# A change to a kernel

A Trainium2 kernel in raw Bass for eight cores. Each change is traced through the code before it is run; then its result is given, and at the end why.

## The inputs

From the reference program:

~~~python
kernel_name = 'mk_prb_d1_jaxref_1024_598236'
def setup_inputs(seed: int = 0):
    np.random.seed(seed)
    _w = jnp.asarray
    def _L0_attn_setup():
        import jax, jax.numpy as jnp
        import numpy as np
        D = 1024
        key = jax.random.key(seed)
        ks = jax.random.split(key, 7)
        s = D ** (-0.5)
        return {'x': jax.random.normal(ks[0], (8, 2048, D), dtype=jnp.float32), 'Wq': jax.random.normal(ks[1], (D, D), dtype=jnp.float32) * s, 'bq': jax.random.normal(ks[2], (D,), dtype=jnp.float32) * 0.01, 'Wk': jax.random.normal(ks[3], (D, D), dtype=jnp.float32) * s, 'bk': jax.random.normal(ks[4], (D,), dtype=jnp.float32) * 0.01, 'Wv': jax.random.normal(ks[5], (D, D), dtype=jnp.float32) * s, 'bv': jax.random.normal(ks[6], (D,), dtype=jnp.float32) * 0.01}
    _L0_attn_in = _L0_attn_setup()
    def _L0_ffn_setup():
        import jax, jax.numpy as jnp
        import numpy as np
        B, S, H, E = (2, 8192, 1024, 8)
        SCALE = 0.5
        key = jax.random.key(seed)
        k1, k2 = jax.random.split(key)
        x = jax.random.normal(k1, (B, S, H), dtype=jnp.float32)
        gate_w = jax.random.normal(k2, (E, H), dtype=jnp.float32) * 0.02
        coeff = SCALE * (1.0 + 0.05 * jnp.arange(E, dtype=jnp.float32))
        expert_w = coeff[:, None, None] * jnp.eye(H, dtype=jnp.float32)
        return {'x': x, 'gate_w': gate_w, 'expert_w': expert_w}
    _L0_ffn_in = _L0_ffn_setup()
    _d = {
        "L0_attn_x": _L0_attn_in["x"],
        "L0_attn_Wq": _L0_attn_in["Wq"],
        "L0_attn_bq": _L0_attn_in["bq"],
        "L0_attn_Wk": _L0_attn_in["Wk"],
        "L0_attn_bk": _L0_attn_in["bk"],
        "L0_attn_Wv": _L0_attn_in["Wv"],
        "L0_attn_bv": _L0_attn_in["bv"],
        "L0_ffn_gate_w": _L0_ffn_in["gate_w"],
        "L0_ffn_expert_w": _L0_ffn_in["expert_w"],
    }
    _x0 = _d["L0_attn_x"]
    _d["L0_attn_x"] = jax.random.normal(jax.random.fold_in(jax.random.key(seed), 1), (8, 4096, 1024), dtype=_x0.dtype)
    del _x0
    return _d
~~~

## The kernel

This version passes the check below. Parts that the changes do not touch are left out, as marked.

~~~python
import contextlib
import numpy as np
import ml_dtypes
import concourse.bass as bass
import concourse.mybir as mybir
from concourse.bass_utils import run_bass_kernel_spmd
F32 = mybir.dt.float32
BF16 = mybir.dt.bfloat16
U32 = mybir.dt.uint32
U8 = mybir.dt.uint8
Act = mybir.ActivationFunctionType
Alu = mybir.AluOpType
AX = mybir.AxisListType.X
S = 4096
D = 1024
E = 8
NT = S // 128
NB = S // 256
NP = 16 * NB
LEAD = 20
NX = 39
C0 = 144
G0 = -6
R0 = 134
CST = [1e-5, 0.0]
def half(n):
    return 2 * C0 + (11 * n) // 2
def units_before(c):
    return min(5 * NT, max(0, (c - G0) * 7 // 6))
T_AT = {half(n): n for n in range(NX)}
H0_AT = {half(n) + 2: n for n in range(NX)}
H1_AT = {half(n) + 4: n for n in range(NX)}
BASE_AT = {c + 1: u // 5 for c in range(G0, NP)
           for u in range(units_before(c), units_before(c + 1)) if u % 5 == 4}
LAST = max(NP, half(NX - 1) // 2 + 6)
def sub_step(b, k):
    return 16 * b + (-3, -2, -1)[k] if k < 3 else 16 * b + 2 * k - 5
SUB_AT = {sub_step(b, k): 8 * b + k for b in range(NB) for k in range(8)}
def build_nc():
    nc = bass.Bass("TRN2", target_bir_lowering=False, dynamic_dma_scratch_size=4096)
    def ext(name, shape, dt=F32):
        return nc.dram_tensor(name, shape, dt, kind="ExternalInput").ap()
    x_h = ext("x", [S, D])
    wq_h = ext("wq", [D, D])
    wk_h = ext("wk", [D, D])
    wv_h = ext("wvT", [D, D])
    ew_h = ext("ewp", [E * 256, 4096])
    gw_h = ext("gwb", [128, E * D])
    bqc_h = ext("bqc", [128, 8])
    bkc_h = ext("bkc", [128, 8])
    bvb_h = ext("bvb", [128, D])
    cst_h = ext("cst", [128, 8])
    idm_h = ext("idm", [128, 128])
    idmb_h = ext("idmb", [128, 128], BF16)
    rc_h = ext("rc", [128, 288])
    tri_h = ext("tri", [128, 256], BF16)
    zb_h = ext("zb", [128, D], BF16)
    zf_h = ext("zf", [128, D])
    out_h = nc.dram_tensor("out", [S + 128, D], F32, kind="ExternalOutput").ap()
    s_Q = nc.dram_tensor("s_Q", [NB, 128, 2048], BF16, kind="Internal").ap()
    s_xnb = nc.dram_tensor("s_xnb", [S + 128, D], BF16, kind="Internal").ap()
    s_W = nc.dram_tensor("s_W", [E * 256, 4096], BF16, kind="Internal").ap()
    base = 4224
    RB = base + 131072
    def at(name, shape, dt, off):
        return nc.alloc_sbuf_tensor_at(name, shape, dt, offset=off)
    V = at("V", [128, NT * D], BF16, base)
    xnT = at("xnT", [128, NT * D], BF16, base + 65536)
    ring = at("ring", [128, LEAD * 512], F32, RB)
    Qb = at("Qb", [128, 2 * 2048], BF16, RB + 40960)
    run = at("run", [128, 512], F32, RB + 49152)
    acc = at("acc", [128, 512], F32, RB + 51200)
    stag = at("stag", [128, 2 * D], F32, RB + 53248)
    ZB = RB + 61440
# ... lines 75 to 92 left out
    ohr = at("ohr", [128, 256], BF16, ZB + 2944)
    cpr = at("cpr", [128, 512], F32, ZB + 3456)
    Fr = at("Fr", [128, 256], F32, ZB + 5504)
    exr = at("exr", [128, 256], F32, ZB + 6528)
    r8 = at("r8", [128, 40], F32, ZB + 7552)
    cmr = at("cmr", [128, 256], F32, ZB + 7712)
    ofr = at("ofr", [128, 256], F32, ZB + 8736)
    posr = at("posr", [128, 32], F32, ZB + 9760)
    ttr = at("ttr", [128, 32], F32, ZB + 9888)
    rr = at("rr", [128, 32], F32, ZB + 10016)
    t39 = at("t39", [128, 4 * 39 + 4], F32, ZB + 10144)
    T1r = at("T1r", [128, 32 * 39], BF16, ZB + 10784)
    Bvr = at("Bvr", [128, 32 * 78], BF16, ZB + 13280)
    Ar = at("Ar", [128, 32 * 128], BF16, ZB + 18272)
    We = at("We", [128, 8 * D], BF16, ZB)
    xg = at("xg", [128, 2 * D], BF16, ZB + 16384)
    xgT = at("xgT", [128, D], BF16, ZB + 20480)
    ye = at("ye", [128, D], F32, ZB + 22528)
    SB = ZB + 28672
    ident = at("ident", [128, 128], F32, SB)
    identb = at("identb", [128, 128], BF16, SB + 512)
    logit = at("logit", [128, 256], F32, SB + 768)
    mv = at("mv", [128, 64], F32, SB + 1792)
    cq = at("cq", [128, 32], F32, SB + 1792)
# ... lines 117 to 119 left out
    rs1 = at("rs1", [128, 32], F32, SB + 2432)
    perm = at("perm", [128, 39], U32, SB + 2048)
    widx = at("widx", [128, 78], U32, SB + 2208)
    cst = at("cst_s", [128, 8], F32, SB + 2560)
    vb = at("vb", [128, 9], F32, SB + 2592)
    bqc = at("bqc_s", [128, 8], F32, SB + 2656)
    bkc = at("bkc_s", [128, 8], F32, SB + 2688)
# ... lines 127 to 129 left out
    linv = at("linv", [128, 2], F32, SB + 2816)
# ... lines 131 to 138 left out
    EPS, ZERO = cst[:, 0:1], cst[:, 1:2]
    nc.const_aps.register(F32, 0.0, ZERO)
    nc.const_aps.register(F32, 1e-5, EPS)
    def slot(j):
        o = 512 * (j % LEAD)
        return ring[:, o:o + 512]
    def ptile(c, t, q):
        o = 1024 * (c % LEAD) + 256 * t + 128 * q
        return ringP[:, o:o + 128]
    with contextlib.ExitStack() as es:
        def sem(name):
            return es.enter_context(nc.semaphore(name))
        pO = [es.enter_context(nc.psum_tensor(f"pO{q}", [128, D], F32)) for q in range(2)]
        pS = es.enter_context(nc.psum_tensor("pS", [128, D], F32))
        pM = es.enter_context(nc.psum_tensor("pM", [128, 512], F32))
        pE = es.enter_context(nc.psum_tensor("pE", [128, 512], F32))
        pMb = pM[:].bitcast(BF16)
        pEb = pE[:].bitcast(BF16)
        ld_c = sem("ld_c")
        ld_id = sem("ld_id")
        ld_bv = sem("ld_bv")
        ld_z = sem("ld_z")
        ld_x = [sem(f"ld_x{p}") for p in range(6)]
        ld_wv = [sem(f"ld_wv{p}") for p in range(8)]
        ld_wqk = sem("ld_wqk")
        v_pre = sem("v_pre")
        v_stat = sem("v_stat")
        a_rstd = sem("a_rstd")
        p_nmr = sem("p_nmr")
        a_xnb = sem("a_xnb")
        st_xnb = [sem(f"st_xnb{p}") for p in range(5)]
        t_tp = sem("t_tp")
# ... lines 171 to 180 left out
        a_Q = sem("a_Q")
# ... lines 182 to 201 left out
        a_P = sem("a_P")
        t_PV = sem("t_PV")
        p_add = sem("p_add")
        p_sum = sem("p_sum")
        p_fold = sem("p_fold")
        t_l = sem("t_l")
        v_l = sem("v_l")
        a_O = sem("a_O")
        v_O = sem("v_O")
        st_out = sem("st_out")
        cw = sem("cw")
        ld_rc = sem("ld_rc")
        v_oh = sem("v_oh")
        t_cnt = sem("t_cnt")
        v_inv = sem("v_inv")
        t_inv = sem("t_inv")
        v_perm = sem("v_perm")
        ld_w = [sem(f"ld_w{h}") for h in range(2)]
        ld_xg = [sem(f"ld_xg{p}") for p in range(2)]
        t_xT = sem("t_xT")
        a_xT = sem("a_xT")
        t_H = sem("t_H")
        a_y = sem("a_y")
        st_y = sem("st_y")
        blk = es.enter_context(nc.Block("main"))
        @blk.sync
        def _(sy):
            def load_x(i):
                p = i % 6
                sy.dma_start(xin[:, p * D:(p + 1) * D],
                             x_h[i * 128:(i + 1) * 128, :]).then_inc(ld_x[p], 16)
            for i in range(3):
                load_x(i)
            sy.dma_start(bvb[:], bvb_h).then_inc(ld_bv, 16)
            for i in range(3, 6):
                load_x(i)
            for i in range(NT):
                sy.wait_ge(a_xnb, i + 1)
                if i + 6 < NT:
                    load_x(i + 6)
                p = i % 5
                sy.dma_start(s_xnb[i * 128:(i + 1) * 128, :],
                             xnb[:, p * D:(p + 1) * D]).then_inc(st_xnb[p], 16)
            sy.wait_ge(v_V, NT)
            sy.wait_ge(t_uB, 1)
            for p in range(5):
                sy.wait_ge(st_xnb[p], 16 * ((NT + 4 - p) // 5))
            for k, e in ((3, 0), (1, 1), (2, 2)):
                sy.dma_start(G1[:, k * D:(k + 1) * D],
                             gw_h[:, e * D:(e + 1) * D]).then_inc(ld_g1, 16)
            for i in range(NT):
                p = i % 3
                if i >= 3:
                    sy.wait_ge(v_pd, i - 2)
                sy.dma_start(px1[:, p * D:(p + 1) * D],
                             x_h[i * 128:(i + 1) * 128, :]).then_inc(ld_px[p], 16)
            sy.dma_start(s_xnb[S:S + 128, :], zb_h).then_inc(ld_z, 16)
            sy.dma_start(out_h[S:S + 128, :], zf_h).then_inc(ld_z, 16)
            sy.wait_ge(v_pd, NT)
            sy.dma_start(px[:, D:2 * D], gw_h[:, 0:D]).then_inc(ld_g2, 16)
            for k in range(5):
                sy.dma_start(G2[:, k * D:(k + 1) * D],
                             gw_h[:, (k + 3) * D:(k + 4) * D]).then_inc(ld_g2, 16)
            def load_rx(i):
                p = i % 2
                if i >= 2:
                    sy.wait_ge(st_base[p], 16 * (i // 2))
                sy.dma_start(px[:, p * D:(p + 1) * D],
                             x_h[i * 128:(i + 1) * 128, :]).then_inc(ld_rx[p], 16)
            load_rx(0)
            sy.wait_ge(v_g2, 1)
            load_rx(1)
            for i in range(NT):
                p = i % 2
                sy.wait_ge(a_base, i + 1)
                sy.dma_start(out_h[i * 128:(i + 1) * 128, :],
                             px[:, p * D:(p + 1) * D]).then_inc(st_base[p], 16)
                if i + 2 < NT:
                    load_rx(i + 2)
            sy.wait_ge(v_rd, NT)
            sy.dma_start(rc[:], rc_h).then_inc(ld_rc, 16)
            sy.dma_start(tri[:], tri_h).then_inc(ld_rc, 16)
            sy.wait_ge(ld_z, 32)
        @blk.gpsimd
        def _(g):
            def load_wqk(n):
                wt, wh = (Wq, wq_h) if n < 8 else (Wk, wk_h)
                k = n % 8
                g.dma_start(wt[:, k * D:(k + 1) * D],
                            wh[k * 128:(k + 1) * 128, :]).then_inc(ld_wqk, 16)
            g.wait_ge(ld_x[0], 16)
            for k in range(8):
                g.dma_start(Wv[:, k * D:(k + 1) * D],
                            wv_h[k * 128:(k + 1) * 128, :]).then_inc(ld_wv[k], 16)
            for k in range(NT // 2):
                g.wait_ge(a_rstd, k + 1)
                g.tensor_tensor(nmr[:, 2 * k:2 * k + 2], nmean[:, 2 * k:2 * k + 2],
                                rstd[:, 2 * k:2 * k + 2], op=Alu.mult).then_inc(p_nmr, 1)
                if k == 1:
                    load_wqk(15)
                if k >= 1:
                    load_wqk(k - 1)
            g.tensor_scalar(rs1[:], rstd[:], 1.0, 1.0, op0=Alu.mult,
                            op1=Alu.add).then_inc(p_rs1, 1)
            def cast_w(n):
                r = slice(64 * n, 64 * n + 64)
                g.dma_start(s_W[r, :].rearrange("r (k f) -> (r k) f", f=D),
                            ew_h[r, :].rearrange("r (k f) -> (r k) f", f=D)
                            ).then_inc(cw, 16)
            adds = 0
            def psum(G):
# ... lines 313 to 316 left out
                if G % 8 == 0:
                    if G >= 8:
                        g.wait_ge(t_l, G // 8)
                    g.tensor_tensor(acc[:], P0, P1, op=Alu.add).then_inc(p_sum, 1)
                else:
                    g.wait_ge(p_sum, G)
                    g.tensor_tensor(acc[:], acc[:], P0, op=Alu.add).then_inc(p_add, 1)
                    adds += 1
                    g.wait_ge(p_add, adds)
                    g.tensor_tensor(acc[:], acc[:], P1, op=Alu.add).then_inc(p_sum, 1)
                if G % 8 == 7:
                    g.wait_ge(p_sum, G + 1)
                    g.tensor_tensor(acc[:, 0:256], acc[:, 0:256], acc[:, 256:512],
                                    op=Alu.add).then_inc(p_fold, 1)
            added = 0
            scattered = 0
            def add_out(b, q):
                g.wait_ge(st_y, 16 * scattered) if scattered else None
                src = stag[:, q * D:(q + 1) * D]
                i = 2 * b + q
                g.dma_start(out_h[i * 128:(i + 1) * 128, :], src,
                            accum_op=Alu.add).then_inc(st_out, 16)
            def gather_w(n, h):
                if n >= 1:
                    g.wait_ge(t_H, 2 * (n - 1) + h + 1)
                g.indirect_dma_start(
                    We[:, h * 4096:(h + 1) * 4096], None,
                    s_W, bass.IndirectOffsetOnAxis(widx[:, 2 * n + h:2 * n + h + 1], 0)
                ).then_inc(ld_w[h], 16)
            def gather_x(n):
                if n >= 2:
                    g.wait_ge(t_xT, n - 1)
                g.indirect_dma_start(
                    xg[:, (n % 2) * D:(n % 2 + 1) * D], None,
                    s_xnb, bass.IndirectOffsetOnAxis(perm[:, n:n + 1], 0)
                ).then_inc(ld_xg[n % 2], 16)
            for c in range(-LEAD, LAST + 1):
                G = (c + 3) // 2
                if c % 2 == 1 and 0 <= G < 8 * NB and G % 8 > 1:
                    psum(G)
                if c % 16 == 15 and 0 <= (c + 1) // 2 < 8 * NB:
                    psum((c + 1) // 2)
                if c % 16 == 0 and 0 <= c < NP:
                    psum(c // 2 + 1)
                n = (c - G0) // 4
                if (c - G0) % 4 == 0 and 0 <= n < 32:
                    cast_w(n)
                if c == R0 + 8:
# ... lines 365 to 367 left out
                    g.wait_ge(ld_z, 32)
                    gather_x(0)
                    g.wait_ge(v_perm, 2)
                    g.wait_ge(cw, 16 * 32)
                    gather_w(0, 0)
                    gather_w(0, 1)
                    gather_x(1)
                    for p in range(2):
                        g.wait_ge(st_base[p], 16 * 16)
                for h in (2 * c - 2, 2 * c - 1):
                    if h in T_AT and T_AT[h] + 2 < NX:
                        gather_x(T_AT[h] + 2)
                    if h in H0_AT and H0_AT[h] + 1 < NX:
                        gather_w(H0_AT[h] + 1, 0)
                    if h in H1_AT:
                        n = H1_AT[h]
                        if n + 1 < NX:
                            gather_w(n + 1, 1)
                        g.wait_ge(a_y, 2 * n + 2)
                        g.wait_ge(st_out, 16 * added)
                        g.indirect_dma_start(
                            out_h, bass.IndirectOffsetOnAxis(perm[:, n:n + 1], 0),
                            ye[:], None, compute_op=Alu.add).then_inc(st_y, 16)
                        scattered += 1
                if c % 16 == 0 and 16 <= c <= NP:
                    b = c // 16 - 1
                    for p in range(2):
                        g.wait_ge(st_base[p], 16 * (b + 1))
                    g.wait_ge(a_O, b + 1)
                    add_out(b, 0)
                    g.wait_ge(v_O, b + 1)
                    add_out(b, 1)
                    added += 2
            g.wait_ge(st_out, 32 * NB)
            g.wait_ge(st_y, 16 * NX)
        @blk.vector
        def _(v):
            v.memset(one_f[:], 1.0)
            v.memset(logit[:], 0.0)
            def stat(k):
                for a in range(2):
                    i = 2 * k + a
                    p = i % 6
                    v.wait_ge(ld_x[p], 16 * (i // 6 + 1))
                    if i >= 4:
                        v.drain()
                    for h in range(2):
                        o = (i % 4) * 12 + 6 * h
                        v.bn_stats(st6[:, o:o + 6],
                                   xin[:, p * D + h * 512:p * D + (h + 1) * 512])
                v.drain()
                for a in range(2):
                    i = 2 * k + a
                    o = (i % 4) * 12
                    v.bn_aggr(mv[:, 2 * i:2 * i + 2], st6[:, o:o + 12])
                v.drain()
                mvk = mv[:, 4 * k:4 * k + 4].rearrange("p (i m) -> p i m", m=2)
                v.tensor_scalar(nmean[:, 2 * k:2 * k + 2], mvk[:, :, 0], -1.0, None,
                                op0=Alu.mult).then_inc(v_stat, 1)
            for k in range(3):
                stat(k)
            v.wait_ge(ld_c, 64)
            v.tensor_copy(bqb[:], bqc[:])
            v.tensor_copy(bkB[:].rearrange("p (c m) -> p c m", c=8),
                          bkc[:].unsqueeze(2).to_broadcast([128, 8, 128])).then_inc(v_pre, 1)
            v.wait_ge(ld_bv, 16)
            pV = [pO[0], pO[1], pS]
            for i in range(NT):
                v.wait_ge(t_V, i + 1)
                v.tensor_tensor(V[:, i * D:(i + 1) * D], pV[i % 3][:], bvb[:],
                                op=Alu.add).then_inc(v_V, 1)
                if i % 2 == 0 and i + 7 < NT:
                    stat((i + 6) // 2)
            v.wait_ge(t_uB, 1)
# ... lines 442 to 447 left out
            def unit(xt, row, i, out):
                v.drain()
                v.scalar_tensor_tensor(dump[:], xt, nmean[:, i:i + 1], row,
                                       op0=Alu.add, op1=Alu.mult, accum_out=out)
# ... lines 452 to 467 left out
            def diff2():
                v.wait_ge(ld_g2, 96)
                for k in range(5):
                    op = v.tensor_tensor(G2[:, k * D:(k + 1) * D], G2[:, k * D:(k + 1) * D],
                                         px[:, D:2 * D], op=Alu.subtract)
                op.then_inc(v_g2, 1)
            def unit2(u):
                i, r = divmod(u, 5)
                p = i % 2
                if r == 0:
                    v.wait_ge(ld_rx[p], 16 * (i // 2 + 1))
                unit(px[:, p * D:(p + 1) * D], G2[:, r * D:(r + 1) * D], i,
                     logit[:, 8 * i + 3 + r:8 * i + 4 + r])
                if r == 4:
                    v.drain()
                    v.sem_inc(v_rd, 1)
            def runmax(j):
# ... lines 485 to 492 left out
                else:
                    v.drain()
                    v.tensor_tensor(run[:], run[:], ps, op=Alu.max).then_inc(v_max, 1)
                if k == 15:
                    v.drain()
                    v.tensor_tensor(run[:, 0:256], run[:, 0:256], run[:, 256:512],
                                    op=Alu.max).then_inc(v_fold, 1)
            def rowmax(b):
                v.wait_ge(t_mT, b + 1)
                v.tensor_reduce(mx[:], pM[:, 0:256].rearrange("p (q k) -> p q k", q=2),
                                axis=AX, op=Alu.max)
                v.drain()
                v.tensor_tensor(mx[:], mx[:], cq[:, 2 * b:2 * b + 2], op=Alu.add)
                v.drain()
                v.tensor_tensor(mx[:], mx[:], cq[:, 2 * b:2 * b + 2],
                                op=Alu.subtract).then_inc(v_mx, 1)
            def sub(G):
                if G % 8 == 0:
                    v.wait_ge(t_mB, G // 8 + 1)
                o = 512 * ((2 * G) % LEAD)
                s4 = ring[:, o:o + 1024].rearrange("p (t q) -> p t q", t=4)
                v.tensor_tensor(s4, s4, pM[:, 256:512].unsqueeze(1).to_broadcast([128, 4, 256]),
                                op=Alu.subtract).then_inc(v_sub, 1)
# ... lines 516 to 530 left out
            def mid(ap, n):
                return ap.unsqueeze(1).to_broadcast([128, n, ap.shape[1]])
            def last(ap, n):
                return ap.unsqueeze(2).to_broadcast([128, ap.shape[1], n])
            def route(k):
# ... lines 536 to 593 left out
                if k == 7:
# ... lines 595 to 609 left out
                    v.drain()
                    v.tensor_reduce(et, ge, axis=AX, op=Alu.add)
                    v.drain()
                    v.tensor_scalar(et, et, 7.0, 256.0, op0=Alu.min, op1=Alu.mult)
                    v.drain()
                    w3 = widx[:].rearrange("p (t h) -> p t h", h=2)
                    v.tensor_scalar(w3[:, :, 0], et, P2, None, op0=Alu.add)
                    v.tensor_scalar(w3[:, :, 1], et, P2, 1.0, op0=Alu.add, op1=Alu.add)
                    v.drain()
                    v.sem_inc(v_perm, 1)
            for c in range(-LEAD, LAST + 1):
                if c % 16 == 14 and 0 <= c < NP:
                    v.wait_ge(t_l, c // 16 + 1)
                    v.reciprocal(linv[:], pM[:, 0:2]).then_inc(v_l, 1)
                if c % 16 == 15 and 0 <= c < NP:
                    b = c // 16
                    v.wait_ge(t_PV, c + 1)
                    if b >= 1:
                        v.wait_ge(st_out, 32 * b)
                    v.drain()
                    v.tensor_scalar(stag[:, D:2 * D], pO[1][:], linv[:, 1:2], None,
                                    op0=Alu.mult).then_inc(v_O, 1)
                first = c in SUB_AT and SUB_AT[c] % 8 == 0
                if c in SUB_AT and not first:
                    sub(SUB_AT[c])
                if c + LEAD < NP:
                    runmax(c + LEAD)
                if c == G0 - 2:
                    diff2()
                for u in range(units_before(c), units_before(c + 1)):
                    unit2(u)
                if 0 <= c - R0 < 8:
                    route(c - R0)
                if (c + 4) % 16 == 0 and 0 <= (c + 4) // 16 < NB:
                    rowmax((c + 4) // 16)
                if first:
                    sub(SUB_AT[c])
        @blk.scalar
        def _(a):
            a.dma_start(identb[:], idmb_h).then_inc(ld_c, 16)
            a.dma_start(cst[:], cst_h).then_inc(ld_c, 16)
            a.dma_start(bqc[:], bqc_h).then_inc(ld_c, 16)
            a.dma_start(bkc[:], bkc_h).then_inc(ld_c, 16)
            a.dma_start(ident[:], idm_h).then_inc(ld_id, 16)
            a.wait_ge(ld_c, 64)
            def small(k):
                a.wait_ge(v_stat, k + 1)
                mvk = mv[:, 4 * k:4 * k + 4].rearrange("p (i m) -> p i m", m=2)
                if k:
                    a.drain()
                a.activation(lnv[:], mvk[:, :, 1], Act.Ln, bias=EPS, scale=1.0)
                a.drain()
                a.activation(rstd[:, 2 * k:2 * k + 2], lnv[:], Act.Exp, bias=ZERO,
                             scale=-0.5).then_inc(a_rstd, 1)
            def norm(i):
                if i % 2 == 0:
                    a.wait_ge(p_nmr, i // 2 + 1)
                if i >= 5:
                    a.wait_ge(t_tp, i - 4)
                    a.wait_ge(st_xnb[i % 5], 16 * (i // 5))
                a.activation(xnb[:, (i % 5) * D:(i % 5 + 1) * D],
                             xin[:, (i % 6) * D:(i % 6 + 1) * D], Act.Identity,
                             bias=nmr[:, i:i + 1], scale=rstd[:, i:i + 1]
                             ).then_inc(a_xnb, 1)
# ... lines 674 to 679 left out
            for i in range(NT):
                a.wait_ge(t_tp, i + 1)
                a.copy(xnT[:, i * D:(i + 1) * D], tpb[i % 2][:]).then_inc(a_xnT, 1)
                if i % 2 == 0 and 2 + i // 2 < NT // 2:
                    small(2 + i // 2)
# ... lines 685 to 687 left out
            for c in range(8):
                a.wait_ge(t_M, c + 1)
                a.copy(Mt[:, c * D:(c + 1) * D], pX[c % 3][:]).then_inc(a_M, 1)
            bank = [pO[0][:, 0:512], pO[0][:, 512:D], pO[1][:, 0:512], pO[1][:, 512:D],
                    pS[:, 0:512], pS[:, 512:D]]
            a.wait_ge(v_vb, 1)
            for k in range(64):
# ... lines 695 to 703 left out
                a.activation(dst, bank[k % 6].rearrange("p (a q) -> p a q", a=2),
                             Act.Identity, bias=vb[:, j:j + 1], scale=1.0).then_inc(a_Q, 1)
                if j == 7 and gq >= 1:
                    a.wait_ge(a_Q, k + 1)
                    for h in range(2):
                        a.dma_start(s_Q[2 * gq + h],
# ... lines 710 to 713 left out
            def evict_x(n):
                a.wait_ge(t_xT, n + 1)
                if n >= 1:
                    a.wait_ge(t_H, 2 * n)
                a.copy(xgT[:], pEb[:]).then_inc(a_xT, 1)
            def evict_y(n, h):
                a.wait_ge(t_H, 2 * n + h + 1)
                if n >= 1 and h == 0:
                    a.wait_ge(st_y, 16 * n)
                a.copy(ye[:, h * 512:(h + 1) * 512], pE[:]).then_inc(a_y, 1)
            def evict_job(h):
                if h in T_AT:
                    evict_x(T_AT[h])
                if h in H0_AT:
                    evict_y(H0_AT[h], 0)
                if h in H1_AT:
                    evict_y(H1_AT[h], 1)
            for c in range(-LEAD, LAST + 1):
                if c % 16 == 15 and 0 <= c < NP:
                    b = c // 16
                    a.wait_ge(v_l, b + 1)
                    a.wait_ge(t_PV, c + 1)
                    if b >= 1:
                        a.wait_ge(st_out, 32 * b)
                    a.activation(stag[:, 0:D], pO[0][:], Act.Copy, bias=0.0,
                                 scale=linv[:, 0:1]).then_inc(a_O, 1)
                evict_job(2 * c)
                j = c + LEAD
                if j < NP:
                    a.wait_ge(t_S, j + 1)
                    if c >= 0:
                        a.wait_ge(p_sum, c // 2 + 1)
                    if j == 8:
                        a.wait_ge(st_Q[1], 32 * 4)
                        a.wait_ge(st_Q[0], 32 * 3)
                    a.copy(slot(j), pS[:, (j % 2) * 512:(j % 2 + 1) * 512]).then_inc(a_S, 1)
                    if j % 16 == 15 and j // 16 + 2 < NB:
                        b = j // 16 + 2
                        a.dma_start(Qb[:, (b % 2) * 2048:(b % 2 + 1) * 2048],
                                    s_Q[b]).then_inc(ld_Qb[b % 2], 16)
                if c - 1 in SUB_AT:
                    G = SUB_AT[c - 1]
                    a.wait_ge(v_sub, G + 1)
                    o = 512 * ((2 * G) % LEAD)
                    src = ring[:, o:o + 1024].rearrange("p (a s) -> p a s", a=2)
                    dst = ringP[:, 2 * o:2 * o + 2048].rearrange(
                        "p (a s) -> p a s", a=2)[:, :, 0:512]
                    a.activation(dst, src, Act.Exp, bias=ZERO,
                                 scale=1.0 / 32.0).then_inc(a_P, 1)
                evict_job(2 * c + 1)
                if c in BASE_AT:
                    i = BASE_AT[c]
                    a.wait_ge(v_rd, i + 1)
                    xp = px[:, (i % 2) * D:(i % 2 + 1) * D]
                    a.activation(xp, xp, Act.Identity, bias=nmr[:, i:i + 1],
                                 scale=rs1[:, i:i + 1]).then_inc(a_base, 1)
        @blk.tensor
        def _(t):
            t.wait_ge(ld_c, 64)
            tpb = [pMb, pEb]
            def turn(i):
                t.wait_ge(a_xnb, i + 1)
                if i >= 2:
                    t.wait_ge(a_xnT, i - 1)
                for dc in range(8):
                    tr = t.transpose(tpb[i % 2][:, dc * 128:(dc + 1) * 128],
                                     xnb[:, (i % 5) * D + dc * 128:
                                         (i % 5) * D + (dc + 1) * 128], identb[:])
                tr.then_inc(t_tp, 1)
            pX = [pO[0], pO[1], pS]
            def vmm(i, dc):
                for h in range(2):
                    mm = t.matmul(pX[i % 3][:, h * 512:(h + 1) * 512], xnT4[:, i, dc, :],
                                  Wv[:, dc * D + h * 512:dc * D + (h + 1) * 512],
                                  start=(dc == 0), stop=(dc == 7))
                return mm
# ... lines 790 to 792 left out
            for dc in range(8):
                t.wait_ge(ld_wv[dc], 16)
                for i in range(3):
                    mm = vmm(i, dc)
# ... lines 797 to 841 left out
            for k in range(64):
                gq, j = divmod(k, 8)
                if k >= 6:
                    t.wait_ge(a_Q, k - 5)
                for dc in range(8):
                    mm = t.matmul(bank[k % 6], Mt[:, dc * D + j * 128:dc * D + (j + 1) * 128],
# ... lines 848 to 850 left out
            def scores(j):
                b, k = divmod(j, 16)
                if j == 0:
                    t.wait_ge(a_Q, 60)
                if j >= 2:
                    t.wait_ge(v_max, j - 1)
                if k == 0 and b >= 2:
                    t.wait_ge(ld_Qb[b % 2], 16 * (b // 2))
                for kt in range(2):
                    o = (j % 2) * 512 + kt * 256
                    for dc in range(8):
                        mm = t.matmul(pS[:, o:o + 256], xnT4[:, 2 * k + kt, dc, :],
                                      Qb4[:, b % 2, dc, :], start=(dc == 0), stop=(dc == 7))
                mm.then_inc(t_S, 1)
            def pv(c):
                b, k = divmod(c, 16)
                if k % 2 == 0:
                    t.wait_ge(a_P, c // 2 + 1)
                if k == 0:
                    t.wait_ge(a_O, b) if b else t.wait_ge(a_Q, 64)
                    t.wait_ge(v_O, b) if b else None
                for kt in range(2):
                    for q in range(2):
                        for h in range(2):
                            mm = t.matmul(pO[q][:, h * 512:(h + 1) * 512], ptile(c, kt, q),
                                          V3[:, 2 * k + kt, h * 512:(h + 1) * 512],
                                          start=(k + kt == 0), stop=(k == 15 and kt == 1))
                mm.then_inc(t_PV, 1)
            def turn_xg(n):
                t.wait_ge(ld_xg[n % 2], 16 * (n // 2 + 1))
                t.wait_ge(a_y, 2 * n) if n else t.wait_ge(v_perm, 1)
                for dc in range(8):
                    tr = t.transpose(pEb[:, dc * 128:(dc + 1) * 128],
                                     xg[:, (n % 2) * D + dc * 128:
                                        (n % 2) * D + (dc + 1) * 128], identb[:])
                tr.then_inc(t_xT, 1)
            def expert(n, h):
                t.wait_ge(ld_w[h], 16 * (n + 1))
                t.wait_ge(a_xT, n + 1) if h == 0 else t.wait_ge(a_y, 2 * n + 1)
                for dc in range(8):
                    mm = t.matmul(pE[:], xgT[:, dc * 128:(dc + 1) * 128],
                                  We[:, h * 4096 + dc * 512:h * 4096 + (dc + 1) * 512],
                                  start=(dc == 0), stop=(dc == 7))
                mm.then_inc(t_H, 1)
            def job(h):
                if h in T_AT:
                    turn_xg(T_AT[h])
                if h in H0_AT:
                    expert(H0_AT[h], 0)
                if h in H1_AT:
                    expert(H1_AT[h], 1)
            for c in range(-LEAD, LAST + 1):
                if 0 <= c < NP:
                    pv(c)
                job(2 * c)
                if c + LEAD < NP:
                    scores(c + LEAD)
                b = (c + 4) // 16
                if (c + 4) % 16 == 0 and 0 <= b < NB:
                    t.wait_ge(v_fold, b + 1)
                    if b == 0:
                        t.wait_ge(ld_id, 16)
                        t.wait_ge(v_vb, 1)
                    else:
                        t.wait_ge(v_sub, 8 * b)
                    if b >= 2:
                        t.wait_ge(v_l, b - 1)
                    for q in range(2):
                        tr = t.transpose(pM[:, q * 128:(q + 1) * 128],
                                         run[:, q * 128:(q + 1) * 128], ident[:])
                    tr.then_inc(t_mT, 1)
                b = (c + 3) // 16
                if (c + 3) % 16 == 0 and 0 <= b < NB:
                    t.wait_ge(v_mx, b + 1)
                if (c + 3) % 16 == 0 and b >= 1:
                    t.wait_ge(p_fold, b)
                    for q in range(2):
# ... lines 928 to 949 left out
def _host_inputs(inputs):
    f32 = np.float32
    bf = ml_dtypes.bfloat16
    def arr(n):
        return np.asarray(inputs[n], f32)
# ... lines 955 to 966 left out
    tri = np.zeros((128, 256), f32)
    tri[:, 0:128] = p[:, None] < p[None, :]
    tri[:, 128:256] = 1.0
    ewp = ew.reshape(E, 2, 512, 8, 128).transpose(0, 4, 1, 3, 2).reshape(E * 256, 4096)
    return {
        "wq": np.ascontiguousarray(arr("L0_attn_Wq")),
        "wk": np.ascontiguousarray(arr("L0_attn_Wk")),
        "wvT": np.ascontiguousarray(arr("L0_attn_Wv").T),
        "ewp": np.ascontiguousarray(ewp),
        "gwb": np.ascontiguousarray(np.broadcast_to(
            arr("L0_ffn_gate_w").reshape(1, E * D), (128, E * D))),
        "bqc": np.ascontiguousarray(arr("L0_attn_bq").reshape(8, 128).T),
        "bkc": np.ascontiguousarray(arr("L0_attn_bk").reshape(8, 128).T),
        "bvb": np.ascontiguousarray(np.broadcast_to(arr("L0_attn_bv"), (128, D))),
        "cst": np.ascontiguousarray(np.broadcast_to(
            np.array(CST + [0.0] * 6, f32), (128, 8))),
        "idm": np.eye(128, dtype=f32),
        "idmb": np.eye(128, dtype=bf),
        "rc": rc,
        "tri": tri.astype(bf),
        "zb": np.zeros((128, D), bf),
        "zf": np.zeros((128, D), f32),
    }
_NC_CACHE = {}
# ... lines 991 to 1003 left out
    if S not in _NC_CACHE:
# ... lines 1005 to 1009 left out
~~~

## The check

Each version is built for the chip and then run in the instruction-level simulator with its race detector on. The run must end, and the outputs must be finite and agree with the reference within bounds. A version can fail by a data race, a semaphore race, a deadlock, NaN or inf, wrong values, a read of memory that it has not written, or a refusal by the build. The simulator fills memory that was never written with NaN and refuses most reads of bytes that still belong to an earlier tile.

## Change 1, to the kernel above

~~~diff
--- before.py
+++ after.py
@@ -19,14 +19,13 @@
 NP = 16 * NB
 LEAD = 20
 NX = 39
-C0 = 144
+C0 = 127
 G0 = -6
-R0 = 134
-CST = [1e-5, 0.0]
+R0 = 117
 def half(n):
-    return 2 * C0 + (11 * n) // 2
+    return 2 * C0 + 6 * n
 def units_before(c):
-    return min(5 * NT, max(0, (c - G0) * 7 // 6))
+    return min(5 * NT, max(0, (c - G0) * 4 // 3))
 T_AT = {half(n): n for n in range(NX)}
 H0_AT = {half(n) + 2: n for n in range(NX)}
 H1_AT = {half(n) + 4: n for n in range(NX)}
@@ -49,7 +48,6 @@
     bqc_h = ext("bqc", [128, 8])
     bkc_h = ext("bkc", [128, 8])
     bvb_h = ext("bvb", [128, D])
-    cst_h = ext("cst", [128, 8])
     idm_h = ext("idm", [128, 128])
     idmb_h = ext("idmb", [128, 128], BF16)
     rc_h = ext("rc", [128, 288])
@@ -105,9 +103,9 @@
     Bvr = at("Bvr", [128, 32 * 78], BF16, ZB + 13280)
     Ar = at("Ar", [128, 32 * 128], BF16, ZB + 18272)
     We = at("We", [128, 8 * D], BF16, ZB)
-    xg = at("xg", [128, 2 * D], BF16, ZB + 16384)
-    xgT = at("xgT", [128, D], BF16, ZB + 20480)
-    ye = at("ye", [128, D], F32, ZB + 22528)
+    xg = at("xg", [128, D], BF16, ZB + 16384)
+    xgT = at("xgT", [128, D], BF16, ZB + 18432)
+    ye = at("ye", [128, 2 * D], F32, ZB + 20480)
     SB = ZB + 28672
     ident = at("ident", [128, 128], F32, SB)
     identb = at("identb", [128, 128], BF16, SB + 512)
@@ -161,6 +159,7 @@
         ld_x = [sem(f"ld_x{p}") for p in range(6)]
         ld_wv = [sem(f"ld_wv{p}") for p in range(8)]
         ld_wqk = sem("ld_wqk")
+        v_cst = sem("v_cst")
         v_pre = sem("v_pre")
         v_stat = sem("v_stat")
         a_rstd = sem("a_rstd")
@@ -207,7 +206,6 @@
         t_l = sem("t_l")
         v_l = sem("v_l")
         a_O = sem("a_O")
-        v_O = sem("v_O")
         st_out = sem("st_out")
         cw = sem("cw")
         ld_rc = sem("ld_rc")
@@ -217,12 +215,12 @@
         t_inv = sem("t_inv")
         v_perm = sem("v_perm")
         ld_w = [sem(f"ld_w{h}") for h in range(2)]
-        ld_xg = [sem(f"ld_xg{p}") for p in range(2)]
+        ld_xg = sem("ld_xg")
         t_xT = sem("t_xT")
         a_xT = sem("a_xT")
         t_H = sem("t_H")
         a_y = sem("a_y")
-        st_y = sem("st_y")
+        st_y = [sem(f"st_y{p}") for p in range(2)]
         blk = es.enter_context(nc.Block("main"))
         @blk.sync
         def _(sy):
@@ -230,11 +228,18 @@
                 p = i % 6
                 sy.dma_start(xin[:, p * D:(p + 1) * D],
                              x_h[i * 128:(i + 1) * 128, :]).then_inc(ld_x[p], 16)
-            for i in range(3):
-                load_x(i)
+            load_x(0)
+            sy.dma_start(identb[:], idmb_h).then_inc(ld_id, 16)
+            load_x(1)
+            load_x(2)
+            sy.wait_ge(ld_wv[4], 16)
+            load_x(3)
             sy.dma_start(bvb[:], bvb_h).then_inc(ld_bv, 16)
-            for i in range(3, 6):
-                load_x(i)
+            load_x(4)
+            load_x(5)
+            sy.dma_start(bqc[:], bqc_h).then_inc(ld_c, 16)
+            sy.dma_start(bkc[:], bkc_h).then_inc(ld_c, 16)
+            sy.dma_start(ident[:], idm_h).then_inc(ld_c, 16)
             for i in range(NT):
                 sy.wait_ge(a_xnb, i + 1)
                 if i + 6 < NT:
@@ -330,11 +335,15 @@
                                     op=Alu.add).then_inc(p_fold, 1)
             added = 0
             scattered = 0
+            def all_scattered():
+                if scattered >= 1:
+                    g.wait_ge(st_y[0], 16 * ((scattered + 1) // 2))
+                if scattered >= 2:
+                    g.wait_ge(st_y[1], 16 * (scattered // 2))
             def add_out(b, q):
-                g.wait_ge(st_y, 16 * scattered) if scattered else None
-                src = stag[:, q * D:(q + 1) * D]
                 i = 2 * b + q
-                g.dma_start(out_h[i * 128:(i + 1) * 128, :], src,
+                g.wait_ge(a_O, i + 1)
+                g.dma_start(out_h[i * 128:(i + 1) * 128, :], stag[:, q * D:(q + 1) * D],
                             accum_op=Alu.add).then_inc(st_out, 16)
             def gather_w(n, h):
                 if n >= 1:
@@ -344,12 +353,19 @@
                     s_W, bass.IndirectOffsetOnAxis(widx[:, 2 * n + h:2 * n + h + 1], 0)
                 ).then_inc(ld_w[h], 16)
             def gather_x(n):
-                if n >= 2:
-                    g.wait_ge(t_xT, n - 1)
+                if n >= 1:
+                    g.wait_ge(t_xT, n)
                 g.indirect_dma_start(
-                    xg[:, (n % 2) * D:(n % 2 + 1) * D], None,
-                    s_xnb, bass.IndirectOffsetOnAxis(perm[:, n:n + 1], 0)
-                ).then_inc(ld_xg[n % 2], 16)
+                    xg[:], None, s_xnb, bass.IndirectOffsetOnAxis(perm[:, n:n + 1], 0)
+                ).then_inc(ld_xg, 16)
+            def scatter_y(n):
+                g.wait_ge(a_y, 2 * n + 2)
+                g.wait_ge(st_out, 16 * added)
+                all_scattered()
+                g.indirect_dma_start(
+                    out_h, bass.IndirectOffsetOnAxis(perm[:, n:n + 1], 0),
+                    ye[:, (n % 2) * D:(n % 2 + 1) * D], None,
+                    compute_op=Alu.add).then_inc(st_y[n % 2], 16)
             for c in range(-LEAD, LAST + 1):
                 G = (c + 3) // 2
                 if c % 2 == 1 and 0 <= G < 8 * NB and G % 8 > 1:
@@ -371,37 +387,34 @@
                     g.wait_ge(cw, 16 * 32)
                     gather_w(0, 0)
                     gather_w(0, 1)
-                    gather_x(1)
                     for p in range(2):
                         g.wait_ge(st_base[p], 16 * 16)
-                for h in (2 * c - 2, 2 * c - 1):
-                    if h in T_AT and T_AT[h] + 2 < NX:
-                        gather_x(T_AT[h] + 2)
+                for h in (2 * c - 1, 2 * c):
+                    if h in T_AT and T_AT[h] + 1 < NX:
+                        gather_x(T_AT[h] + 1)
                     if h in H0_AT and H0_AT[h] + 1 < NX:
                         gather_w(H0_AT[h] + 1, 0)
+                    if h in H1_AT and H1_AT[h] + 1 < NX:
+                        gather_w(H1_AT[h] + 1, 1)
+                for h in (2 * c - 2, 2 * c - 1):
                     if h in H1_AT:
-                        n = H1_AT[h]
-                        if n + 1 < NX:
-                            gather_w(n + 1, 1)
-                        g.wait_ge(a_y, 2 * n + 2)
-                        g.wait_ge(st_out, 16 * added)
-                        g.indirect_dma_start(
-                            out_h, bass.IndirectOffsetOnAxis(perm[:, n:n + 1], 0),
-                            ye[:], None, compute_op=Alu.add).then_inc(st_y, 16)
+                        scatter_y(H1_AT[h])
                         scattered += 1
                 if c % 16 == 0 and 16 <= c <= NP:
                     b = c // 16 - 1
                     for p in range(2):
                         g.wait_ge(st_base[p], 16 * (b + 1))
-                    g.wait_ge(a_O, b + 1)
+                    all_scattered()
                     add_out(b, 0)
-                    g.wait_ge(v_O, b + 1)
                     add_out(b, 1)
                     added += 2
             g.wait_ge(st_out, 32 * NB)
-            g.wait_ge(st_y, 16 * NX)
+            g.wait_ge(st_y[0], 16 * 20)
+            g.wait_ge(st_y[1], 16 * 19)
         @blk.vector
         def _(v):
+            v.memset(cst[:, 0:1], 1e-5)
+            v.memset(cst[:, 1:2], 0.0).then_inc(v_cst, 1)
             v.memset(one_f[:], 1.0)
             v.memset(logit[:], 0.0)
             def stat(k):
@@ -426,7 +439,7 @@
                                 op0=Alu.mult).then_inc(v_stat, 1)
             for k in range(3):
                 stat(k)
-            v.wait_ge(ld_c, 64)
+            v.wait_ge(ld_c, 48)
             v.tensor_copy(bqb[:], bqc[:])
             v.tensor_copy(bkB[:].rearrange("p (c m) -> p c m", c=8),
                           bkc[:].unsqueeze(2).to_broadcast([128, 8, 128])).then_inc(v_pre, 1)
@@ -621,14 +634,6 @@
                 if c % 16 == 14 and 0 <= c < NP:
                     v.wait_ge(t_l, c // 16 + 1)
                     v.reciprocal(linv[:], pM[:, 0:2]).then_inc(v_l, 1)
-                if c % 16 == 15 and 0 <= c < NP:
-                    b = c // 16
-                    v.wait_ge(t_PV, c + 1)
-                    if b >= 1:
-                        v.wait_ge(st_out, 32 * b)
-                    v.drain()
-                    v.tensor_scalar(stag[:, D:2 * D], pO[1][:], linv[:, 1:2], None,
-                                    op0=Alu.mult).then_inc(v_O, 1)
                 first = c in SUB_AT and SUB_AT[c] % 8 == 0
                 if c in SUB_AT and not first:
                     sub(SUB_AT[c])
@@ -646,12 +651,7 @@
                     sub(SUB_AT[c])
         @blk.scalar
         def _(a):
-            a.dma_start(identb[:], idmb_h).then_inc(ld_c, 16)
-            a.dma_start(cst[:], cst_h).then_inc(ld_c, 16)
-            a.dma_start(bqc[:], bqc_h).then_inc(ld_c, 16)
-            a.dma_start(bkc[:], bkc_h).then_inc(ld_c, 16)
-            a.dma_start(ident[:], idm_h).then_inc(ld_id, 16)
-            a.wait_ge(ld_c, 64)
+            a.wait_ge(v_cst, 1)
             def small(k):
                 a.wait_ge(v_stat, k + 1)
                 mvk = mv[:, 4 * k:4 * k + 4].rearrange("p (i m) -> p i m", m=2)
@@ -718,9 +718,10 @@
                 a.copy(xgT[:], pEb[:]).then_inc(a_xT, 1)
             def evict_y(n, h):
                 a.wait_ge(t_H, 2 * n + h + 1)
-                if n >= 1 and h == 0:
-                    a.wait_ge(st_y, 16 * n)
-                a.copy(ye[:, h * 512:(h + 1) * 512], pE[:]).then_inc(a_y, 1)
+                if n >= 2 and h == 0:
+                    a.wait_ge(st_y[n % 2], 16 * (n // 2))
+                o = (n % 2) * D + h * 512
+                a.copy(ye[:, o:o + 512], pE[:]).then_inc(a_y, 1)
             def evict_job(h):
                 if h in T_AT:
                     evict_x(T_AT[h])
@@ -735,8 +736,9 @@
                     a.wait_ge(t_PV, c + 1)
                     if b >= 1:
                         a.wait_ge(st_out, 32 * b)
-                    a.activation(stag[:, 0:D], pO[0][:], Act.Copy, bias=0.0,
-                                 scale=linv[:, 0:1]).then_inc(a_O, 1)
+                    for q in range(2):
+                        a.activation(stag[:, q * D:(q + 1) * D], pO[q][:], Act.Copy,
+                                     bias=0.0, scale=linv[:, q:q + 1]).then_inc(a_O, 1)
                 evict_job(2 * c)
                 j = c + LEAD
                 if j < NP:
@@ -769,7 +771,7 @@
                                  scale=rs1[:, i:i + 1]).then_inc(a_base, 1)
         @blk.tensor
         def _(t):
-            t.wait_ge(ld_c, 64)
+            t.wait_ge(ld_id, 16)
             tpb = [pMb, pEb]
             def turn(i):
                 t.wait_ge(a_xnb, i + 1)
@@ -867,22 +869,22 @@
                 if k % 2 == 0:
                     t.wait_ge(a_P, c // 2 + 1)
                 if k == 0:
-                    t.wait_ge(a_O, b) if b else t.wait_ge(a_Q, 64)
-                    t.wait_ge(v_O, b) if b else None
+                    t.wait_ge(a_O, 2 * b - 1) if b else t.wait_ge(a_Q, 64)
                 for kt in range(2):
                     for q in range(2):
+                        if k + kt == 0 and q == 1 and b:
+                            t.wait_ge(a_O, 2 * b)
                         for h in range(2):
                             mm = t.matmul(pO[q][:, h * 512:(h + 1) * 512], ptile(c, kt, q),
                                           V3[:, 2 * k + kt, h * 512:(h + 1) * 512],
                                           start=(k + kt == 0), stop=(k == 15 and kt == 1))
                 mm.then_inc(t_PV, 1)
             def turn_xg(n):
-                t.wait_ge(ld_xg[n % 2], 16 * (n // 2 + 1))
+                t.wait_ge(ld_xg, 16 * (n + 1))
                 t.wait_ge(a_y, 2 * n) if n else t.wait_ge(v_perm, 1)
                 for dc in range(8):
                     tr = t.transpose(pEb[:, dc * 128:(dc + 1) * 128],
-                                     xg[:, (n % 2) * D + dc * 128:
-                                        (n % 2) * D + (dc + 1) * 128], identb[:])
+                                     xg[:, dc * 128:(dc + 1) * 128], identb[:])
                 tr.then_inc(t_xT, 1)
             def expert(n, h):
                 t.wait_ge(ld_w[h], 16 * (n + 1))
@@ -909,7 +911,6 @@
                 if (c + 4) % 16 == 0 and 0 <= b < NB:
                     t.wait_ge(v_fold, b + 1)
                     if b == 0:
-                        t.wait_ge(ld_id, 16)
                         t.wait_ge(v_vb, 1)
                     else:
                         t.wait_ge(v_sub, 8 * b)
@@ -978,8 +979,6 @@
         "bqc": np.ascontiguousarray(arr("L0_attn_bq").reshape(8, 128).T),
         "bkc": np.ascontiguousarray(arr("L0_attn_bk").reshape(8, 128).T),
         "bvb": np.ascontiguousarray(np.broadcast_to(arr("L0_attn_bv"), (128, D))),
-        "cst": np.ascontiguousarray(np.broadcast_to(
-            np.array(CST + [0.0] * 6, f32), (128, 8))),
         "idm": np.eye(128, dtype=f32),
         "idmb": np.eye(128, dtype=bf),
         "rc": rc,
~~~

### Trace

1. Hunks in order.
 - Constants: `C0=127`, `R0=117`, `half(n)=2*C0+6*n`, unit rate 4/3, `CST` gone.
 - `cst_h` gone.
 - `xg` halves, `xgT` moves, `ye` doubles.
 - Semaphores: `v_cst` new, `v_O` gone, `ld_xg` single, `st_y` a pair.
 - Sync queue: `identb`, `bqc`, `bkc` and `ident` loads move here; a wait on `ld_wv[4]` is added.
 - Pool: `all_scattered`, `add_out`, `gather_x`, `scatter_y`, gather timing, final waits.
 - Vector: two memsets of `cst`; wait on `ld_c` becomes 48; the `stag` write is removed.
 - Scalar: loads removed; `evict_y` alternates halves; both `stag` halves are written.
 - Tensor: first wait is `ld_id`; `pv` waits change; `turn_xg` uses one buffer; the `ld_id` wait in the loop goes.
 - Host: `cst` removed.

2. Schedule. `half(n)=254+6n` is always even, so T(n) falls at c=127+3n, H0 at 128+3n, H1 at 129+3n. For n=38 these are 241, 242, 243. `LAST=max(256, 482//2+6=247)=256`, so the last scatter, at c=244, lies inside the loop. Units: `(c+6)*4//3` reaches 160 at c=114, so the last unit runs at c=113. At most two units fall in one step, so at most one has `u%5==4` and the keys of `BASE_AT` do not collide; the last is 114. `route(0)` is at 117, after it. `cast_w(31)` is at c=118, before the wait at R0+8=125. All counts are complete.

3. Does unit i starve on its `px` slot? Unit i needs `load_rx(i)`, which needs the store of i-2, which needs `a_base` one step after unit 5(i-2)+4. That unit lies six units, about 4.5 steps, before unit 5i. Scalar and sync reach it without needing a later vector step. No cycle.

4. Start. Sync issues x0, `identb`, x1, x2, then `sy.wait_ge(ld_wv[4], 16)`. Pool issues those weights after only `g.wait_ge(ld_x[0], 16)`, so it closes. `ld_c` receives three DMAs, 48, and vector waits for 48, the whole total. `ld_id` receives one, 16, and the tensor engine waits for 16 before `identb`. Is `ident` loaded before `transpose(..., ident[:])`? The tensor engine waits `v_vb` and `v_fold`, which vector issues after `v.wait_ge(ld_c, 48)`. Ordered. Any wait on `ld_c` in left-out lines is not visible.

5. `cst`. Columns 0 and 1 are memset, and the second memset carries `v_cst`. Scalar waits `v_cst` before reading EPS or ZERO; no printed read touches columns 2 to 7. The first memset has no increment of its own: does the second one cover it? The Trainium skill's VectorE page says the next op does not start until the pipe empties unless the two are unheld, and its TensorE page says ACT/DVE queues are strict FIFO. Both outputs start in quadrant 0, so the hold does not apply and overlap of starts is conceivable, but both are one-element memsets in one in-order pipe, with the second's completion behind the first's. A small residual doubt remains.

6. Space. `xg` ZB+16384..18432, `xgT` 18432..20480, `ye` 20480..28672; `SB=ZB+28672`. Exactly full, no overlap with `ident`. Earlier tenants: `Bvr` ends at 18272 and `Ar` at 26464, both route buffers. The first writes (`gather_x(0)`, then `evict_x(0)` after `t_xT`, then `evict_y(0,0)` after `t_H`) follow routing through `v_perm`; the lines just before `gather_x(0)` are left out. The newly used top, 26624..28672, is written first by `evict_y(1,·)`. That needs `t_H` 3, hence `gather_w(1,0)`, which Pool issues after `g.wait_ge(st_base[p], 16 * 16)` for both p. So even if `px` lies there (its offset is left out), its last store has landed.

7. Single `xg`. `gather_x(n+1)` waits `t_xT` n+1, so the transposes of n have read it; `turn_xg(n+1)` waits `ld_xg` 16(n+2). Only one gather is in flight, so the count is unambiguous. For n=38: the gather at c=238 waits `t_xT` 38, and the read waits 16*39.

8. Deadlock from gathering in the same step? Pool at c=127 waits `t_xT` 1, from tensor `job(254)` at c=127, which needs `ld_xg` 16 from Pool at c=125. Pool at 128 waits `t_H` 1, from tensor at 128; that needs `pv(128)`, so `a_P` 65 (scalar 126) and `a_O` 15, 16 (scalar 127). Scalar 127 needs `p_sum` 64, from `psum(63)` at Pool 123. Generally tensor's job at c needs scalar up to c-1; scalar's copy at c-1 needs psums Pool finished by c-1. `psum(66)` at Pool 129 needs scalar's exp at 128, where `evict_y(0,0)` needs tensor at 128 only. No loop.

9. Expert chain. `expert(n,0)` at 128+3n needs `gather_w(n,0)`, issued at 125+3n; `expert(n,1)` needs `a_y` 2n+1 from scalar at 128+3n; `turn_xg(n+1)` at 130+3n needs `a_y` 2n+2 from scalar at 129+3n. `evict_y(n,0)` waits `st_y[n%2]` 16*(n//2): n=2 waits for scatter 0, n=38 for nineteen even scatters, the last being 36. Scatter n-2 is issued at Pool 124+3n, earlier than the evict at 128+3n. This holds.

10. Accumulates into `out_h`. `scatter_y(n)` runs with `scattered==n` and waits for ceil(n/2) even and floor(n/2) odd scatters, plus `st_out` 16*added; `add_out` follows `all_scattered()`. The DMA page warns that accumulates on the same bytes lose writes unless the earlier semaphore is awaited; every pair here is. The two `add_out` DMAs of a block touch different rows. Final counts: 20 even and 19 odd make 39.

11. `stag` and `pO`. Scalar increments `a_O` twice per block; `add_out(b,q)` waits 2b+q+1. `pv` at k=0 waits 2b-1 for `pO[0]`, and 2b before q=1 writes `pO[1]`; the accumulators hold separate banks, so `pO[0]` may be written while `pO[1]` is read. `linv[:,1:2]` is now read by scalar: the next reciprocal waits `t_l`, which tensor issues after a `pv` that waited for both `a_O`. The `stag` rewrite waits `st_out` 32*b. Removing vector's `t_PV` wait: ring slots stay protected, since `scores(c+20)` follows `pv(c)` on the tensor queue, whose matmuls complete in program order, before scalar's copy.

12. Phase of `route`. R0 mod 16 goes from 6 to 5, so `rowmax` at c=124 now follows `route(7)` in the same vector step. Tensor at c=125 waits `v_mx`, which follows `route(7)`. A cycle would need `route(7)` to await tensor work placed after that wait; those lines of `route` and of the tensor loop are left out. C0-R0 stays 10, so the routing-to-expert distance is unchanged.

13. Weighing: no printed line fails. The riskiest new access is `evict_y(1,·)` into the top of `ye`, closed by the `st_base` wait ahead of `gather_w(1,0)`. What remains open is the unseen routing phase (a possible deadlock) and the unsignalled first memset. The expectation is that this version passes.

Verdict before the run: it passes the check (chance of passing: 80 in 100).

### Result

The version passed the check. It also gave the right result on a Trainium2 chip.

## Why change 1 passed

A near version failed with a data race:

~~~text
RaceCondition: Single-core race (core 0)
READ(out) without proper synchronization with prior op WRITE(out) that updates st_y0 to 288, but this READ only waited on st_y0 >= 272. Both are SDMA packets (numbered per (queue, engine) ring, over the whole run, in the order their producers registered them): prior is packet #227 on SWDGE queue 0 (qPoolDynamic) engine 0; current is packet #231 on SWDGE queue 0 (qPoolDynamic) engine 0: same ring (engine 0), but no packet from #227 up to (not including) #231 carries DMB, and a bit on the later packet itself orders nothing before it. Remedy: DMB on the earlier packet (or one between them) if the [cut]
[cut]
~~~

From that version to this one:

~~~diff
--- before.py
+++ after.py
@@ -362,4 +362,5 @@
                 g.wait_ge(a_y, 2 * n + 2)
                 g.wait_ge(st_out, 16 * added)
+                all_scattered()
                 g.indirect_dma_start(
                     out_h, bass.IndirectOffsetOnAxis(perm[:, n:n + 1], 0),
~~~

The weakest place is two scatters accumulating into `out_h`. The former kernel had one `ye`, and `evict_y(n,0)` waited `st_y` 16*n, so scatter n could not be issued until scatter n-1 had landed. With two halves, `evict_y` waits only `st_y[n % 2]` at 16*(n//2), which is scatter n-2. The wait on `a_y` therefore no longer covers scatter n-1. The `all_scattered()` call inside `scatter_y` restores that order: with `scattered==n` it waits for every earlier scatter on both semaphores.

The near version lacks that line. Its message says a READ of `out` waited `st_y0 >= 272` while the prior WRITE brings `st_y0` to 288. Scatter 34 is the eighteenth even one, 16*18=288. The reader is scatter 35: `evict_y(34,0)` on the scalar queue had waited for 16*17=272, and nothing before scatter 35 waited for more. Scatter 36 already has 288 behind it, through `evict_y(36,0)`. Scatters 34 and 35 are issued at c=232 and 235, and no `add_out`, with its own `all_scattered()`, falls between. The message does not name the pair; the counts single it out.

The deciding rule is the DMA page's, and the message agrees: an accumulating DMA reads its destination and writes it later, and one queue does not order a later DMA's read or write after an earlier DMA's write; the page's cure is to wait for the earlier DMA's semaphore.

The trace in hindsight. The forecast was right. Step 10 decided it: it counts ceil(n/2) even and floor(n/2) odd scatters awaited before each new one, and applies the warning on accumulates. It does not say that the old order came through the single `ye`. Step 13 ranks the top of `ye` as the riskiest access instead, while the near run shows it was the scatter pair.



Steps 6, 8, 11 and 12 lean on left-out lines (the `px` offset, `psum`'s waits, the `t_l` increment, `route`). The pass settles the routing-phase deadlock of step 12 for this program. The unsignalled first memset of step 5 raised no report, and the chip gave the right result.

To carry over. When a single staging buffer feeding accumulating scatters is split in two, check whether its reuse wait was also what ordered consecutive scatters into the same output, and look for an explicit wait on the other half's semaphore.
